# A change to a kernel

A Trainium2 kernel in Tile for eight cores. Each change is traced through the code before it is run; then its result is given, and at the end why.

## The kernel

This version passes the check below.

~~~python
import numpy as np
import ml_dtypes
from concourse import mybir
import concourse.bass as bass
BF = mybir.dt.bfloat16
F32 = mybir.dt.float32
F16 = mybir.dt.float16
ACT = mybir.ActivationFunctionType
ALU = mybir.AluOpType
AX = mybir.AxisListType
SQ8 = float(1.0 / np.sqrt(8.0))
EPS = 1e-5
def input_shard_spec():
    s = ("core_a", "core_b", "hbm")
    return {"x": (s, None, None), "ctx_1024": (s, None, None)}
def _consts():
    p = np.arange(128)
    ident = np.eye(128, dtype=np.float32)
    blk = ((p[:, None] // 8) == (p[None, :] // 8)).astype(np.float32)
    mask4 = (((p[:, None] // 8) % 4) == np.arange(4)[None, :]).astype(np.float32)
    cb = np.concatenate([ident, blk], axis=1).astype(ml_dtypes.bfloat16)
    cf = np.concatenate([ident, mask4], axis=1).astype(np.float32)
    return cb, cf
def kernel(tc, ins, outs):
    nc = tc.nc
    x, ctx = ins["x"], ins["ctx_1024"]
    out = outs[0]
    cb_np, cf_np = _consts()
    cb_d = nc.inline_tensor(cb_np, name="cb_tab")
    cf_d = nc.inline_tensor(cf_np, name="cf_tab")
    from contextlib import ExitStack
    es = ExitStack()
    cst = es.enter_context(tc.sbuf_pool(name="cst", bufs=1))
    wk2 = es.enter_context(tc.sbuf_pool(name="wk2", bufs=2))
    wk4 = es.enter_context(tc.sbuf_pool(name="wk4", bufs=4))
    ps_s = es.enter_context(tc.psum_pool(name="ps_s", bufs=3))
    ps_m = es.enter_context(tc.psum_pool(name="ps_m", bufs=1))
    def T(shape, dt, name):
        return cst.tile(shape, dt, name=name)
    x_sb = T([128, 4, 128], BF, "x_sb")
    ctx_sb = T([128, 4, 128], BF, "ctx_sb")
    blk_sb = T([128, 128], BF, "blk_sb")
    idf_sb = T([128, 128], F32, "idf_sb")
    mask4 = T([128, 4], F32, "mask4")
    wq_sb = T([128, 16, 8], BF, "wq_sb")
    wk_sb = T([128, 16, 8], BF, "wk_sb")
    wv_sb = T([128, 16, 8], BF, "wv_sb")
    bv_sb = T([128, 128], BF, "bv_sb")
    wo_sb = T([128, 128], BF, "wo_sb")
    xwo_sb = T([128, 128], BF, "xwo_sb")
    xw8 = T([8, 3, 8], BF, "xw8")
    w1_sb = T([128, 4, 128], BF, "w1_sb")
    b1_sb = T([128, 4], BF, "b1_sb")
    w2_sb = T([128, 512], BF, "w2_sb")
    b2_sb = T([128, 128], BF, "b2_sb")
    rows = T([128, 3, 128], BF, "rows")
    E0 = T([128, 512], BF, "E0")
    idb_t = T([128, 128], BF, "idb")
    idb = idb_t[:]
    idf = idf_sb[:]
    blk = blk_sb[:]
    PE_, ACT_, DVE_, POOL_, SP_ = (mybir.EngineType.PE, mybir.EngineType.Activation, mybir.EngineType.DVE,
                                   mybir.EngineType.Pool, mybir.EngineType.SP)
    def psb(shape, dt, name):
        return ps_s.tile(shape, dt, name=name, tag="s")
    M = [ps_m.tile([128, 512], F32, name=f"M{i}") for i in range(2)]
    def bfv(i, lo, n):
        return M[i][:, lo:lo + n // 2].bitcast(BF)
    ms = tc.manual_schedule(engines={PE_, ACT_, DVE_, POOL_, SP_})
    ms.__enter__()
    xr = x[:, :, :].rearrange("b t d -> t b d")
    nc.sync.dma_start(x_sb[:, 0:1, :], xr[:, 0:1, :])
    nc.sync.dma_start(wq_sb[:], ins["L0_attn_wq"][:, :, :].rearrange("h d e -> d h e"))
    nc.sync.dma_start(wk_sb[:], ins["L0_attn_wk"][:, :, :].rearrange("h d e -> d h e"))
    nc.sync.dma_start(x_sb[:, 1:4, :], xr[:, 1:4, :])
    nc.sync.dma_start(wv_sb[:], ins["L0_attn_wv"][:, :, :].rearrange("h d e -> d h e"))
    nc.sync.dma_start(bv_sb[:], ins["L0_attn_bv"][:, :, :].rearrange("h o e -> (h o e)").partition_broadcast(128))
    nc.sync.dma_start(wo_sb[:], ins["L0_attn_wo"][:, :])
    nc.sync.dma_start(ctx_sb[:], ctx[:, :, :].rearrange("b t d -> t b d"))
    nc.sync.dma_start(xw8[:, 0, :], ins["L0_xattn_Wk"][:, :])
    nc.sync.dma_start(xw8[:, 1, :], ins["L0_xattn_Wq"][:, :])
    nc.sync.dma_start(xw8[:, 2, :], ins["L0_xattn_Wv"][:, :])
    nc.sync.dma_start(blk_sb[:], cb_d[:, 128:256])
    nc.sync.dma_start(xwo_sb[:], ins["L0_xattn_Wo"][:, :])
    nc.sync.dma_start(w1_sb[:], ins["L0_ffn_W1"][:, :].rearrange("(c p) d -> p c d", p=128))
    nc.sync.dma_start(w2_sb[:], ins["L0_ffn_W2"][:, :])
    nc.sync.dma_start(idf_sb[:], cf_d[:, 0:128])
    nc.sync.dma_start(b1_sb[:], ins["L0_ffn_b1"][:].rearrange("(c p) -> p c", p=128))
    nc.sync.dma_start(b2_sb[:], ins["L0_ffn_b2"][:].partition_broadcast(128))
    warm = T([128, 1], F32, "warm")
    nc.vector.memset(warm[:], 0.0)
    nc.vector.memset(E0[:], 0.0)
    nc.vector.memset(E0[0:1, :], 1.0)
    nc.vector.memset(rows[:], 0.0)
    wdump = T([128, 1], F32, "wdump")
    nc.scalar.activation(wdump[:], warm[:], ACT.Exp)
    nc.gpsimd.memset(idb, 0.0)
    nc.gpsimd.affine_select(out=idb, in_=idb, compare_op=ALU.not_equal, fill=1.0, base=0,
                            pattern=[[-1, 128]], channel_multiplier=1)
    nc.gpsimd.dma_start(mask4[:], cf_d[:, 128:132])
    for i, nm in enumerate(("L0_attn_bq", "L0_attn_bk")):
        nc.gpsimd.dma_start(rows[0:1, i, :], ins[nm][:, :, :].rearrange("h o e -> o (h e)"))
    nc.gpsimd.dma_start(rows[0:1, 2, :], ins["L0_attn_bo"][:].unsqueeze(0))
    nhalf = T([128, 4], F32, "nhalf")
    nc.gpsimd.memset(nhalf[:], -0.5)
    eps4 = T([128, 4], F32, "eps4")
    nc.gpsimd.memset(eps4[:], EPS)
    V9 = T([128, 4, 16, 9], BF, "V9")
    C9 = T([128, 4, 16, 9], BF, "C9")
    nc.gpsimd.memset(V9[:, :, :, 8:9], 1.0)
    nc.gpsimd.memset(C9[:, :, :, 8:9], 1.0)
    r255 = T([1, 128], F32, "r255")
    nc.gpsimd.memset(r255[:], 1.0 / 255.0)
    r127 = T([2, 128], F32, "r127")
    nc.gpsimd.memset(r127[:], 1.0 / 127.0)
    neg = T([128, 512], F16, "neg")
    nc.gpsimd.memset(neg[:], -1536.0)
    c1536 = T([128, 1], F32, "c1536")
    nc.gpsimd.memset(c1536[:], 1536.0)
    wq2 = wq_sb[:].rearrange("p h e -> p (h e)")
    wk2_ = wk_sb[:].rearrange("p h e -> p (h e)")
    wv2 = wv_sb[:].rearrange("p h e -> p (h e)")
    xT = T([128, 512], BF, "xT")
    Qm = T([128, 4, 512], BF, "Qm")
    QT = T([128, 384], BF, "QT")
    KT = T([128, 512], BF, "KT")
    woT = T([128, 128], BF, "woT")
    ua = psb([128, 2, 512], F32, "ua")
    ub = psb([128, 2, 512], F32, "ub")
    uc = psb([128, 2, 512], F32, "uc")
    nwarm = [0]
    def filler(t, n):
        for _ in range(n):
            nc.tensor.matmul(t, E0[:, 0:128], E0[:, :], start=True, stop=True)
    filler(uc[:, 0, :], 5)
    b0 = slice(0, 128)
    x0T_ps = bfv(0, 0, 128)
    nc.tensor.transpose(x0T_ps, x_sb[:, 0, :], idb)
    nc.vector.tensor_copy(xT[:, b0], x0T_ps)
    nc.tensor.matmul(ua[:, 0, b0], rows[:, 0, :], E0[:, b0], start=True, stop=False)
    nc.tensor.matmul(ua[:, 0, b0], wq2, xT[:, b0], start=False, stop=True)
    for j in range(2):
        nc.vector.tensor_scalar(Qm[:, j, b0], ua[:, 0, b0], mask4[:, j:j + 1], None, ALU.mult)
    for j in range(2, 4):
        nc.scalar.activation(Qm[:, j, b0], ua[:, 0, b0], ACT.Copy, scale=mask4[:, j:j + 1])
    nc.tensor.matmul(ua[:, 1, b0], rows[:, 1, :], E0[:, b0], start=True, stop=False)
    nc.tensor.matmul(ua[:, 1, b0], wk2_, xT[:, b0], start=False, stop=True)
    nc.vector.tensor_copy(KT[:, b0], ua[:, 1, b0])
    KKm = T([128, 4, 512], BF, "KKm")
    x1 = T([128, 4, 128], BF, "x1")
    x1T = T([128, 4, 128], BF, "x1T")
    x2 = T([128, 4, 128], F32, "x2")
    x2b = T([128, 4, 128], F32, "x2b")
    stat = T([128, 2, 4], F32, "stat")
    wo2T = T([128, 128], BF, "wo2T")
    PT, units, On, OT, Ysb, rd, mv, rs = {}, {}, {}, {}, {}, {}, {}, {}
    def S(k):
        n, u = k // 2, k % 2
        t = units[k] = psb([128, 2, 4, 128], F32, "sc")
        bs = slice(128 * (n % 4), 128 * (n % 4) + 128)
        if n < 4:
            for g in (2 * u, 2 * u + 1):
                r = slice(32 * g, 32 * g + 32)
                nc.tensor.matmul(t[:, g % 2], KT[r, bs], Qm[r, :, bs], start=True, stop=True, tile_position=(32 * g, 0))
        else:
            for j in range(4):
                for g in (2 * u, 2 * u + 1):
                    r = slice(32 * g, 32 * g + 32)
                    nc.tensor.matmul(t[:, g % 2, j, :], KKm[r, j, bs], x1T[r, n - 4, :], start=True, stop=True,
                                     tile_position=(32 * g, 0))
    def Ex(k):
        n, u = k // 2, k % 2
        if u == 0:
            PT[n] = wk2.tile([128, 2, 8, 128], BF, name="PT", tag="PT")
        nc.scalar.activation(PT[n][:, u].rearrange("p h q -> p (h q)"),
                             units[k][:].rearrange("p a h q -> p (a h q)"), ACT.Exp, scale=SQ8)
    def AV(n):
        Vn = V9 if n < 4 else C9
        for h in range(16):
            nc.tensor.matmul(M[n % 2][:, 9 * h:9 * h + 9], PT[n][:, h // 8, h % 8, :], Vn[:, n % 4, h, :],
                             start=True, stop=True)
    def onorm(n):
        O = M[n % 2][:, 0:144].rearrange("p (h e) -> p h e", e=9)
        rd[n] = wk2.tile([128, 16], F32, name="rd", tag="rd")
        nc.vector.reciprocal(rd[n][:], O[:, :, 8])
        On[n] = wk2.tile([128, 16, 8], BF, name="On", tag="On")
        nc.vector.tensor_tensor(On[n][:], O[:, :, 0:8], rd[n][:].unsqueeze(2).to_broadcast([128, 16, 8]), ALU.mult)
    def OTt(n):
        nc.tensor.transpose(bfv(n % 2, 144, 128), On[n][:].rearrange("p h e -> p (h e)"), idb)
    def OTc(n):
        OT[n] = wk2.tile([128, 128], BF, name="OT", tag="OT")
        nc.vector.tensor_copy(OT[n][:], bfv(n % 2, 144, 128))
    def WO(n):
        Y = M[n % 2][:, 208:336]
        if n < 4:
            nc.tensor.matmul(Y, E0[:, 0:128], rows[:, 2, :], start=True, stop=False)
            nc.tensor.matmul(Y, xT[:, 128 * n:128 * n + 128], idb, start=False, stop=False)
            nc.tensor.matmul(Y, OT[n][:], woT[:], start=False, stop=True)
        else:
            nc.tensor.matmul(Y, x1T[:, n - 4, :], idb, start=True, stop=False)
            nc.tensor.matmul(Y, OT[n][:], wo2T[:], start=False, stop=True)
    def bn(n):
        Y = M[n % 2][:, 208:336]
        st = wk2.tile([128, 6], F32, name="st", tag="st")
        nc.vector.bn_stats(st[:], Y)
        mv[n] = wk2.tile([128, 2], F32, name="mv", tag="mv")
        nc.vector.bn_aggr(mv[n][:], st[:])
        ve = wk2.tile([128, 1], F32, name="ve", tag="ve")
        nc.gpsimd.tensor_tensor(ve[:], mv[n][:, 1:2], eps4[:, 0:1], ALU.add)
        rs[n] = wk2.tile([128, 1], F32, name="rs", tag="rs")
        nc.gpsimd.tensor_tensor(rs[n][:], ve[:], nhalf[:, 0:1], ALU.pow)
    def ycopy(n):
        Ysb[n] = wk2.tile([128, 128], F32, name="Ysb", tag="Ysb")
        nc.vector.tensor_copy(Ysb[n][:], M[n % 2][:, 208:336])
    def lnorm(n):
        if n < 4:
            nc.vector.tensor_scalar(x1[:, n, :], Ysb[n][:], mv[n][:, 0:1], rs[n][:, 0:1], ALU.subtract, ALU.mult)
        else:
            b = n - 4
            nc.vector.tensor_scalar(x2[:, b, :], Ysb[n][:], mv[n][:, 0:1], rs[n][:, 0:1], ALU.subtract, ALU.mult)
            nc.vector.tensor_reduce(stat[:, 0, b:b + 1], x2[:, b, :], AX.X, ALU.max)
            nc.vector.tensor_reduce(stat[:, 1, b:b + 1], x2[:, b, :], AX.X, ALU.min, negate=True)
            nc.gpsimd.tensor_tensor(x2b[:, b, :], x2[:, b, :], b2_sb[:], ALU.add)
    def xTt(n):
        nc.tensor.transpose(bfv(n % 2, 336, 128), x1[:, n, :], idb)
    def xTc(n):
        nc.vector.tensor_copy(x1T[:, n, :], bfv(n % 2, 336, 128))
    def rest_qk():
        for b in range(1, 4):
            nc.tensor.transpose(ub[:, 0, 0:192].bitcast(BF)[:, 128 * (b - 1):128 * b], x_sb[:, b, :], idb)
        nc.vector.tensor_copy(xT[:, 128:512], ub[:, 0, 0:192].bitcast(BF))
        nc.tensor.matmul(uc[:, 0, 0:384], rows[:, 0, :], E0[:, 0:384], start=True, stop=False)
        nc.tensor.matmul(uc[:, 0, 0:384], wq2, xT[:, 128:512], start=False, stop=True)
        nc.tensor.matmul(uc[:, 1, 0:384], rows[:, 1, :], E0[:, 0:384], start=True, stop=False)
        nc.tensor.matmul(uc[:, 1, 0:384], wk2_, xT[:, 128:512], start=False, stop=True)
        nc.vector.tensor_copy(QT[:], uc[:, 0, 0:384])
        for j in range(4):
            nc.vector.tensor_scalar(Qm[:, j, 128:256], QT[:, 0:128], mask4[:, j:j + 1], None, ALU.mult)
        nc.vector.tensor_copy(KT[:, 128:512], uc[:, 1, 0:384])
        for j in range(4):
            nc.gpsimd.tensor_scalar(Qm[:, j, 256:512], QT[:, 128:384], mask4[:, j:j + 1], 0.0, ALU.mult, ALU.add)
    def v_side():
        for b in range(4):
            nc.tensor.matmul(M[1][:, 128 * b:128 * b + 128], xT[:, 128 * b:128 * b + 128], wv2, start=True, stop=True)
        bvb = bv_sb[:].rearrange("p (h e) -> p h e", e=8)
        for b in range(4):
            nc.vector.tensor_tensor(V9[:, b, :, 0:8], M[1][:, 128 * b:128 * b + 128].rearrange("p (h e) -> p h e", e=8),
                                    bvb, ALU.add)
    def wo_side():
        nc.tensor.transpose(bfv(0, 0, 128), wo_sb[:], idb)
        nc.vector.tensor_copy(woT[:], bfv(0, 0, 128))
    cT = T([128, 512], BF, "cT")
    w8 = T([8, 3, 16, 8], BF, "w8")
    id8 = T([8, 16, 8], BF, "id8")
    BDM = T([128, 128], BF, "BDM")
    BDv = T([128, 128], BF, "BDv")
    KKT = T([128, 512], BF, "KKT")
    xwoT = T([128, 128], BF, "xwoT")
    r2 = lambda ap: ap.rearrange("p h e -> p (h e)")
    bc = lambda ap, n: ap.unsqueeze(1).to_broadcast([8, n, 8])
    def c_side_pool():
        nc.gpsimd.tensor_copy(id8[:], bc(idb[0:8, 0:8], 16))
        for i in range(3):
            nc.gpsimd.tensor_copy(w8[:, i], bc(xw8[:, i, :], 16))
        for b in range(4):
            nc.gpsimd.tensor_copy(C9[:, b, :, 0:8], ctx_sb[:, b, :].rearrange("p (h e) -> p h e", e=8))
    def c_side1():
        for b in range(4):
            nc.tensor.transpose(bfv(1, 0, 512)[:, 128 * b:128 * b + 128], ctx_sb[:, b, :], idb)
        nc.vector.tensor_copy(cT[:], bfv(1, 0, 512))
        nc.tensor.matmul(M[1][:, 256:384], r2(w8[:, 0]), r2(w8[:, 1]), start=True, stop=True)
        nc.tensor.matmul(M[1][:, 384:512], r2(id8[:]), r2(w8[:, 2]), start=True, stop=True)
        nc.vector.tensor_tensor(BDM[:], M[1][:, 256:384], blk, ALU.mult)
        nc.vector.tensor_tensor(BDv[:], M[1][:, 384:512], blk, ALU.mult)
    def c_side2():
        nc.tensor.matmul(M[1][:], BDM[:], cT[:], start=True, stop=True)
        nc.vector.tensor_copy(KKT[:], M[1][:])
        for j in range(4):
            nc.gpsimd.tensor_scalar(KKm[:, j, 0:256], KKT[:, 0:256], mask4[:, j:j + 1], 0.0, ALU.mult, ALU.add)
    def c_side3():
        for j in range(4):
            nc.gpsimd.tensor_scalar(KKm[:, j, 256:512], KKT[:, 256:512], mask4[:, j:j + 1], 0.0, ALU.mult, ALU.add)
    def xwo_1():
        nc.tensor.transpose(bfv(0, 0, 128), xwo_sb[:], idb)
        nc.vector.tensor_copy(xwoT[:], bfv(0, 0, 128))
    def xwo_2():
        nc.tensor.matmul(M[0][:, 0:128], BDv[:], xwoT[:], start=True, stop=True)
        nc.vector.tensor_copy(wo2T[:], M[0][:, 0:128])
    wm = T([128, 2], F32, "wm")
    wmm = T([2, 1], F32, "wmm")
    wmd = T([2, 2], F32, "wmd")
    sw = T([128, 2], F32, "sw")
    isw = T([128, 2], F32, "isw")
    b1f = T([128, 4], F32, "b1f")
    wsrc = (w1_sb[:].rearrange("p c d -> p (c d)"), w2_sb[:])
    wqa = [T([128, 512], F16, f"wqa{i}") for i in range(2)]
    wqq = [T([128, 512], BF, f"wqq{i}") for i in range(2)]
    wqT = [T([128, 4, 128], BF, f"wqT{i}") for i in range(2)]
    def wq_max(i):
        nc.vector.tensor_reduce(wm[:, i:i + 1], wsrc[i], AX.X, ALU.max, apply_absolute_value=True)
    def wq_s1():
        nc.tensor.transpose(M[1][0:2, 384:512], wm[:], idf)
        nc.vector.tensor_reduce(wmm[:], M[1][0:2, 384:512], AX.X, ALU.max)
        nc.vector.tensor_scalar(wmd[:], idf[0:2, 0:2], wmm[:, 0:1], None, ALU.mult)
    def wq_s2():
        nc.tensor.matmul(M[0][:, 400:402], r127[:], wmd[:], start=True, stop=True)
        nc.vector.tensor_scalar(sw[:], M[0][:, 400:402], 1e-8, None, ALU.max)
        nc.vector.reciprocal(isw[:], sw[:])
    def wq_a(i):
        nc.gpsimd.tensor_scalar(wqa[i][:], wsrc[i], isw[:, i:i + 1], 1536.0, ALU.mult, ALU.add)
    def wq_b(i):
        nc.vector.tensor_scalar(wqa[i][:], wqa[i][:], 1536.0 + 127.0, 1536.0 - 127.0, ALU.min, ALU.max)
    def wq_c(i):
        nc.gpsimd.tensor_scalar(wqq[i][:], wqa[i][:], -1536.0, 1.0, ALU.add, ALU.mult)
    def wq_t(i):
        for c in range(4):
            nc.tensor.transpose(bfv(i, 0, 512)[:, 128 * c:128 * c + 128], wqq[i][:, 128 * c:128 * c + 128], idb)
        nc.vector.tensor_copy(wqT[i][:].rearrange("p c d -> p (c d)"), bfv(i, 0, 512))
    def b1cast():
        nc.vector.tensor_copy(b1f[:], b1_sb[:])
    side = {
        0: [v_side, wo_side],
        1: [c_side1, c_side2],
        2: [xwo_1, xwo_2, c_side3, b1cast],
        3: [lambda: wq_max(0)],
        4: [lambda: wq_max(1)],
        5: [wq_s1],
        6: [wq_s2, lambda: wq_a(0), lambda: wq_a(1)],
        7: [lambda: wq_b(0), lambda: wq_c(0)],
        8: [lambda: wq_b(1), lambda: wq_c(1)],
    }
    S(0)
    S(1)
    rest_qk()
    c_side_pool()
    for n in range(0, 11):
        if n < 8:
            Ex(2 * n)
            Ex(2 * n + 1)
        pa, pb, pc = n - 1, n - 2, n - 3
        if 0 <= pa < 8:
            AV(pa)
        if 0 <= pc < 4:
            xTt(pc)
        if 0 <= pb < 8:
            bn(pb)
        if 0 <= pc < 4:
            xTc(pc)
        if 0 <= pa < 8:
            onorm(pa)
        if 2 * n + 2 < 16:
            S(2 * n + 2)
            S(2 * n + 3)
        if 0 <= pb < 8:
            ycopy(pb)
        if 0 <= pa < 8:
            OTt(pa)
            OTc(pa)
            WO(pa)
        if 0 <= pb < 8:
            lnorm(pb)
        for f in side.get(n, ()):
            f()
    wq_t(0)
    wq_t(1)
    w1T, w2T = wqT
    ms.__exit__(None, None, None)
    def pm(shape, dt, name):
        return psb(shape, dt, name)
    x2T_ps = psb([128, 512], F32, "x2T_ps")
    for b in range(4):
        nc.tensor.transpose(x2T_ps[:, 128 * b:128 * b + 128], x2[:, b, :], idf)
    def allreduce_max(st2, k):
        t_ps = psb([1, 2, 128], F32, f"gt_ps{k}")
        for i in range(2):
            nc.tensor.transpose(t_ps[:, i, :], st2[:, i:i + 1], idf)
        mine = T([1, 2], F32, f"gmine{k}")
        nc.vector.tensor_reduce(mine[:], t_ps[:], AX.X, ALU.max)
        every = T([1, 8, 2], F32, f"gevery{k}")
        with tc.collective(replica_groups=[list(range(8))], shared_outs=[every[:]], sems=1) as cc:
            inc = cc.remote_dma_broadcast_einops(every[:], mine[:], remote_sem=cc.sems[0], repeat="R p f -> S p R f")
            cc.wait_inc(cc.sems[0], inc, acquire=[every[:]])
        g_ps = psb([128, 8, 2], F32, f"g_ps{k}")
        nc.tensor.matmul(g_ps[:].rearrange("p r s -> p (r s)"), r255[:], every[:].rearrange("p r s -> p (r s)"), start=True, stop=True)
        g = T([128, 2], F32, f"g{k}")
        nc.vector.tensor_reduce(g[:], g_ps[:].rearrange("p r s -> p s r"), AX.X, ALU.max)
        s = T([128, 1], F32, f"s{k}")
        nc.vector.tensor_scalar(s[:], g[:, 0:1], g[:, 1:2], 1e-8, ALU.add, ALU.max)
        inv = T([128, 1], F32, f"inv{k}")
        nc.vector.reciprocal(inv[:], s[:])
        z = T([128, 1], F32, f"z{k}")
        nc.vector.tensor_scalar(z[:], g[:, 1:2], inv[:, 0:1], 255.0, ALU.mult, ALU.mult)
        z2 = T([128, 1], F32, f"z2{k}")
        nc.vector.tensor_scalar(z2[:], z[:], 0.0, 255.0, ALU.max, ALU.min)
        z16 = T([128, 1], F16, f"z16{k}")
        nc.vector.tensor_scalar(z16[:], z2[:], 1536.0, None, ALU.add)
        lo = T([128, 2], F32, f"lo{k}")
        nc.vector.tensor_scalar(lo[:, 0:1], z16[:], -1.0, 3072.0, ALU.mult, ALU.add)
        nc.vector.tensor_scalar(lo[:, 1:2], z16[:], -1.0, 3072.0 + 255.0, ALU.mult, ALU.add)
        sx = T([128, 1], F32, f"sx{k}")
        nc.vector.tensor_scalar(sx[:], s[:], sw[:, k:k + 1], None, ALU.mult)
        return inv, lo, sx
    st1 = T([128, 2], F32, "st1")
    nc.vector.tensor_reduce(st1[:], stat[:], AX.X, ALU.max)
    inv, lo, sx = allreduce_max(st1, 0)
    xa = T([128, 512], F16, "xa")
    nc.scalar.activation(xa[:], x2T_ps[:], ACT.Identity, bias=c1536[:, 0:1], scale=inv[:, 0:1])
    xq = T([128, 512], F16, "xq")
    nc.vector.tensor_scalar(xq[:], xa[:], lo[:, 0:1], lo[:, 1:2], ALU.max, ALU.min)
    h = T([128, 4, 512], BF, "h")
    mx = T([128, 512], BF, "mx")
    mn = T([128, 512], BF, "mn")
    for c in range(4):
        if c % 2 == 0:
            hp = psb([128, 2, 512], F32, "h_ps")
        nc.tensor.matmul(hp[:, c % 2, :], w1T[:, c, :], neg[:], start=True, stop=False)
        nc.tensor.matmul(hp[:, c % 2, :], w1T[:, c, :], xq[:], start=False, stop=True)
        nc.scalar.activation(h[:, c, :], hp[:, c % 2, :], ACT.Gelu, bias=b1f[:, c:c + 1], scale=sx[:, 0:1])
        if c == 1:
            nc.vector.tensor_tensor(mx[:], h[:, 0, :], h[:, 1, :], ALU.max)
            nc.vector.tensor_tensor(mn[:], h[:, 0, :], h[:, 1, :], ALU.min)
        elif c > 1:
            nc.vector.tensor_tensor(mx[:], mx[:], h[:, c, :], ALU.max)
            nc.vector.tensor_tensor(mn[:], mn[:], h[:, c, :], ALU.min)
    st2 = T([128, 2], F32, "st2")
    nc.vector.tensor_reduce(st2[:, 0:1], mx[:], AX.X, ALU.max)
    nc.vector.tensor_reduce(st2[:, 1:2], mn[:], AX.X, ALU.min, negate=True)
    inv2, lo2, sx2 = allreduce_max(st2, 1)
    ha = T([128, 4, 512], F16, "ha")
    hq = T([128, 4, 512], F16, "hq")
    o_ps = pm([128, 4, 128], F32, "o_ps")
    for c in range(4):
        if c % 2 == 0:
            nc.vector.tensor_scalar(ha[:, c, :], h[:, c, :], inv2[:, 0:1], 1536.0, ALU.mult, ALU.add)
        else:
            nc.scalar.activation(ha[:, c, :], h[:, c, :], ACT.Identity, bias=c1536[:, 0:1], scale=inv2[:, 0:1])
        nc.vector.tensor_scalar(hq[:, c, :], ha[:, c, :], lo2[:, 0:1], lo2[:, 1:2], ALU.max, ALU.min)
    for t in range(4):
        for c in range(4):
            nc.tensor.matmul(o_ps[:, t, :], neg[:, 0:128], w2T[:, c, :], start=(c == 0), stop=False)
        for c in range(4):
            nc.tensor.matmul(o_ps[:, t, :], hq[:, c, 128 * t:128 * t + 128], w2T[:, c, :], start=False, stop=(c == 3))
    y = T([128, 4, 128], BF, "y")
    for t in range(4):
        pre = wk2.tile([128, 128], F32, name="pre", tag="pre")
        nc.vector.scalar_tensor_tensor(pre[:], o_ps[:, t, :], sx2[:, 0:1], x2b[:, t, :], ALU.mult, ALU.add)
        st = wk2.tile([128, 6], F32, name="st", tag="st")
        nc.vector.bn_stats(st[:], pre[:])
        mv = wk2.tile([128, 2], F32, name="mv", tag="mv")
        nc.vector.bn_aggr(mv[:], st[:])
        ve = wk2.tile([128, 1], F32, name="ve", tag="ve")
        nc.gpsimd.tensor_tensor(ve[:], mv[:, 1:2], eps4[:, 0:1], ALU.add)
        rs = wk2.tile([128, 1], F32, name="rs", tag="rs")
        nc.gpsimd.tensor_tensor(rs[:], ve[:], nhalf[:, 0:1], ALU.pow)
        nc.vector.tensor_scalar(y[:, t, :], pre[:], mv[:, 0:1], rs[:, 0:1], ALU.subtract, ALU.mult)
    ally = T([128, 8, 512], BF, "ally")
    with tc.collective(replica_groups=[list(range(8))], shared_outs=[ally[:]], sems=1) as cc:
        inc = cc.remote_dma_broadcast_einops(ally[:], y[:].rearrange("p t d -> p (t d)"), remote_sem=cc.sems[0], repeat="R p f -> S p R f")
        cc.wait_inc(cc.sems[0], inc, acquire=[ally[:]])
    nc.sync.dma_start(out[:, :, :].rearrange("rb t d -> t rb d"), ally[:].rearrange("p r (b d) -> p (r b) d", b=4))
    es.close()
~~~

## The check

Each version is built for the chip and then run in the instruction-level simulator with its race detector on. The run must end, and the outputs must be finite and agree with the reference within bounds. A version can fail by a data race, a semaphore race, a deadlock, NaN or inf, wrong values, a read of memory that it has not written, or a refusal by the build. The simulator fills memory that was never written with NaN and refuses most reads of bytes that still belong to an earlier tile. Tile gives a tile its slot at its first write; tiles of one tag take their slots in the order in which the code first writes them, while other ready work may be reordered; a deadlock over slots is found when the kernel is built.

## Change 1, to the kernel above

~~~diff
--- before.py
+++ after.py
@@ -53,7 +53,9 @@
     b1_sb = T([128, 4], BF, "b1_sb")
     w2_sb = T([128, 512], BF, "w2_sb")
     b2_sb = T([128, 128], BF, "b2_sb")
-    rows = T([128, 3, 128], BF, "rows")
+    rows = T([128, 2, 128], BF, "rows")
+    bo_sb = T([128, 128], BF, "bo_sb")
+    xb = T([128, 4, 128], F32, "xb")
     E0 = T([128, 512], BF, "E0")
     idb_t = T([128, 128], BF, "idb")
     idb = idb_t[:]
@@ -68,14 +70,18 @@
         return M[i][:, lo:lo + n // 2].bitcast(BF)
     ms = tc.manual_schedule(engines={PE_, ACT_, DVE_, POOL_, SP_})
     ms.__enter__()
+    nc.vector.memset(rows[:], 0.0)
     xr = x[:, :, :].rearrange("b t d -> t b d")
     nc.sync.dma_start(x_sb[:, 0:1, :], xr[:, 0:1, :])
     nc.sync.dma_start(wq_sb[:], ins["L0_attn_wq"][:, :, :].rearrange("h d e -> d h e"))
     nc.sync.dma_start(wk_sb[:], ins["L0_attn_wk"][:, :, :].rearrange("h d e -> d h e"))
+    for i, nm in enumerate(("L0_attn_bq", "L0_attn_bk")):
+        nc.sync.dma_start(rows[0:1, i, :], ins[nm][:, :, :].rearrange("h o e -> o (h e)"))
     nc.sync.dma_start(x_sb[:, 1:4, :], xr[:, 1:4, :])
     nc.sync.dma_start(wv_sb[:], ins["L0_attn_wv"][:, :, :].rearrange("h d e -> d h e"))
     nc.sync.dma_start(bv_sb[:], ins["L0_attn_bv"][:, :, :].rearrange("h o e -> (h o e)").partition_broadcast(128))
     nc.sync.dma_start(wo_sb[:], ins["L0_attn_wo"][:, :])
+    nc.sync.dma_start(bo_sb[:], ins["L0_attn_bo"][:].partition_broadcast(128))
     nc.sync.dma_start(ctx_sb[:], ctx[:, :, :].rearrange("b t d -> t b d"))
     nc.sync.dma_start(xw8[:, 0, :], ins["L0_xattn_Wk"][:, :])
     nc.sync.dma_start(xw8[:, 1, :], ins["L0_xattn_Wq"][:, :])
@@ -90,17 +96,12 @@
     warm = T([128, 1], F32, "warm")
     nc.vector.memset(warm[:], 0.0)
     nc.vector.memset(E0[:], 0.0)
-    nc.vector.memset(E0[0:1, :], 1.0)
-    nc.vector.memset(rows[:], 0.0)
+    nc.vector.memset(E0[0:1, 0:384], 1.0)
     wdump = T([128, 1], F32, "wdump")
     nc.scalar.activation(wdump[:], warm[:], ACT.Exp)
     nc.gpsimd.memset(idb, 0.0)
     nc.gpsimd.affine_select(out=idb, in_=idb, compare_op=ALU.not_equal, fill=1.0, base=0,
                             pattern=[[-1, 128]], channel_multiplier=1)
-    nc.gpsimd.dma_start(mask4[:], cf_d[:, 128:132])
-    for i, nm in enumerate(("L0_attn_bq", "L0_attn_bk")):
-        nc.gpsimd.dma_start(rows[0:1, i, :], ins[nm][:, :, :].rearrange("h o e -> o (h e)"))
-    nc.gpsimd.dma_start(rows[0:1, 2, :], ins["L0_attn_bo"][:].unsqueeze(0))
     nhalf = T([128, 4], F32, "nhalf")
     nc.gpsimd.memset(nhalf[:], -0.5)
     eps4 = T([128, 4], F32, "eps4")
@@ -125,27 +126,32 @@
     QT = T([128, 384], BF, "QT")
     KT = T([128, 512], BF, "KT")
     woT = T([128, 128], BF, "woT")
-    ua = psb([128, 2, 512], F32, "ua")
-    ub = psb([128, 2, 512], F32, "ub")
+    ua = psb([128, 128], F32, "ua")
+    ub = psb([128, 128], F32, "ub")
     uc = psb([128, 2, 512], F32, "uc")
-    nwarm = [0]
-    def filler(t, n):
+    def filler(t, n, w=512):
         for _ in range(n):
-            nc.tensor.matmul(t, E0[:, 0:128], E0[:, :], start=True, stop=True)
+            nc.tensor.matmul(t[:, 0:w], E0[:, 384:512], E0[:, 0:w], start=True, stop=True)
     filler(uc[:, 0, :], 5)
     b0 = slice(0, 128)
-    x0T_ps = bfv(0, 0, 128)
-    nc.tensor.transpose(x0T_ps, x_sb[:, 0, :], idb)
-    nc.vector.tensor_copy(xT[:, b0], x0T_ps)
-    nc.tensor.matmul(ua[:, 0, b0], rows[:, 0, :], E0[:, b0], start=True, stop=False)
-    nc.tensor.matmul(ua[:, 0, b0], wq2, xT[:, b0], start=False, stop=True)
-    for j in range(2):
-        nc.vector.tensor_scalar(Qm[:, j, b0], ua[:, 0, b0], mask4[:, j:j + 1], None, ALU.mult)
-    for j in range(2, 4):
-        nc.scalar.activation(Qm[:, j, b0], ua[:, 0, b0], ACT.Copy, scale=mask4[:, j:j + 1])
-    nc.tensor.matmul(ua[:, 1, b0], rows[:, 1, :], E0[:, b0], start=True, stop=False)
-    nc.tensor.matmul(ua[:, 1, b0], wk2_, xT[:, b0], start=False, stop=True)
-    nc.vector.tensor_copy(KT[:, b0], ua[:, 1, b0])
+    b1 = slice(128, 256)
+    b13 = slice(128, 512)
+    nc.tensor.transpose(bfv(0, 0, 128), x_sb[:, 0, :], idb)
+    nc.vector.tensor_copy(xT[:, b0], bfv(0, 0, 128))
+    nc.vector.tensor_reduce(mask4[:], idb.rearrange("p (g j e) -> p j g e", g=4, j=4), AX.XY, ALU.add)
+    filler(uc[:, 0, :], 2)
+    nc.tensor.matmul(ua[:], wq2, xT[:, b0], start=True, stop=False)
+    nc.tensor.matmul(ua[:], rows[:, 0, :], E0[:, b0], start=False, stop=True)
+    nc.tensor.matmul(ub[:], wk2_, xT[:, b0], start=True, stop=False)
+    nc.tensor.matmul(ub[:], rows[:, 1, :], E0[:, b0], start=False, stop=True)
+    def qmask(o, src):
+        nc.vector.tensor_tensor(o, src.unsqueeze(1).to_broadcast([128, 4, 128]),
+                                mask4[:].unsqueeze(2).to_broadcast([128, 4, 128]), ALU.mult)
+    qmask(Qm[:, :, b0], ua[:])
+    nc.scalar.activation(KT[:, b0], ub[:], ACT.Copy)
+    for b in range(1, 4):
+        nc.tensor.transpose(bfv(1, 0, 384)[:, 128 * (b - 1):128 * b], x_sb[:, b, :], idb)
+    nc.vector.tensor_copy(xT[:, b13], bfv(1, 0, 384))
     KKm = T([128, 4, 512], BF, "KKm")
     x1 = T([128, 4, 128], BF, "x1")
     x1T = T([128, 4, 128], BF, "x1T")
@@ -191,61 +197,58 @@
         OT[n] = wk2.tile([128, 128], BF, name="OT", tag="OT")
         nc.vector.tensor_copy(OT[n][:], bfv(n % 2, 144, 128))
     def WO(n):
-        Y = M[n % 2][:, 208:336]
-        if n < 4:
-            nc.tensor.matmul(Y, E0[:, 0:128], rows[:, 2, :], start=True, stop=False)
-            nc.tensor.matmul(Y, xT[:, 128 * n:128 * n + 128], idb, start=False, stop=False)
-            nc.tensor.matmul(Y, OT[n][:], woT[:], start=False, stop=True)
-        else:
-            nc.tensor.matmul(Y, x1T[:, n - 4, :], idb, start=True, stop=False)
-            nc.tensor.matmul(Y, OT[n][:], wo2T[:], start=False, stop=True)
+        nc.tensor.matmul(M[n % 2][:, 208:336], OT[n][:], (woT if n < 4 else wo2T)[:], start=True, stop=True)
     def bn(n):
-        Y = M[n % 2][:, 208:336]
+        Ysb[n] = wk2.tile([128, 128], F32, name="Ysb", tag="Ysb")
+        resid = xb[:, n, :] if n < 4 else x1[:, n - 4, :]
+        nc.vector.tensor_tensor(Ysb[n][:], M[n % 2][:, 208:336], resid, ALU.add)
         st = wk2.tile([128, 6], F32, name="st", tag="st")
-        nc.vector.bn_stats(st[:], Y)
+        nc.vector.bn_stats(st[:], Ysb[n][:])
         mv[n] = wk2.tile([128, 2], F32, name="mv", tag="mv")
         nc.vector.bn_aggr(mv[n][:], st[:])
         ve = wk2.tile([128, 1], F32, name="ve", tag="ve")
         nc.gpsimd.tensor_tensor(ve[:], mv[n][:, 1:2], eps4[:, 0:1], ALU.add)
         rs[n] = wk2.tile([128, 1], F32, name="rs", tag="rs")
         nc.gpsimd.tensor_tensor(rs[n][:], ve[:], nhalf[:, 0:1], ALU.pow)
-    def ycopy(n):
-        Ysb[n] = wk2.tile([128, 128], F32, name="Ysb", tag="Ysb")
-        nc.vector.tensor_copy(Ysb[n][:], M[n % 2][:, 208:336])
-    def lnorm(n):
         if n < 4:
-            nc.vector.tensor_scalar(x1[:, n, :], Ysb[n][:], mv[n][:, 0:1], rs[n][:, 0:1], ALU.subtract, ALU.mult)
+            nc.gpsimd.tensor_scalar(x1[:, n, :], Ysb[n][:], mv[n][:, 0:1], rs[n][:, 0:1], ALU.subtract, ALU.mult)
         else:
             b = n - 4
-            nc.vector.tensor_scalar(x2[:, b, :], Ysb[n][:], mv[n][:, 0:1], rs[n][:, 0:1], ALU.subtract, ALU.mult)
-            nc.vector.tensor_reduce(stat[:, 0, b:b + 1], x2[:, b, :], AX.X, ALU.max)
-            nc.vector.tensor_reduce(stat[:, 1, b:b + 1], x2[:, b, :], AX.X, ALU.min, negate=True)
-            nc.gpsimd.tensor_tensor(x2b[:, b, :], x2[:, b, :], b2_sb[:], ALU.add)
+            mm = wk2.tile([128, 2], F32, name="mm", tag="mm")
+            nc.vector.tensor_reduce(mm[:, 0:1], Ysb[n][:], AX.X, ALU.max)
+            nc.vector.tensor_reduce(mm[:, 1:2], Ysb[n][:], AX.X, ALU.min)
+            mms[n] = mm
+    def stats2(n):
+        b = n - 4
+        mm = mms[n]
+        nc.vector.tensor_scalar(stat[:, :, b], mm[:], mv[n][:, 0:1], rs[n][:, 0:1], ALU.subtract, ALU.mult)
+        eng = nc.gpsimd if n < 7 else nc.vector
+        eng.tensor_scalar(x2[:, b, :], Ysb[n][:], mv[n][:, 0:1], rs[n][:, 0:1], ALU.subtract, ALU.mult)
+        nc.gpsimd.tensor_tensor(x2b[:, b, :], x2[:, b, :], b2_sb[:], ALU.add)
+    mms = {}
     def xTt(n):
         nc.tensor.transpose(bfv(n % 2, 336, 128), x1[:, n, :], idb)
     def xTc(n):
         nc.vector.tensor_copy(x1T[:, n, :], bfv(n % 2, 336, 128))
     def rest_qk():
-        for b in range(1, 4):
-            nc.tensor.transpose(ub[:, 0, 0:192].bitcast(BF)[:, 128 * (b - 1):128 * b], x_sb[:, b, :], idb)
-        nc.vector.tensor_copy(xT[:, 128:512], ub[:, 0, 0:192].bitcast(BF))
-        nc.tensor.matmul(uc[:, 0, 0:384], rows[:, 0, :], E0[:, 0:384], start=True, stop=False)
-        nc.tensor.matmul(uc[:, 0, 0:384], wq2, xT[:, 128:512], start=False, stop=True)
-        nc.tensor.matmul(uc[:, 1, 0:384], rows[:, 1, :], E0[:, 0:384], start=True, stop=False)
-        nc.tensor.matmul(uc[:, 1, 0:384], wk2_, xT[:, 128:512], start=False, stop=True)
-        nc.vector.tensor_copy(QT[:], uc[:, 0, 0:384])
+        nc.tensor.matmul(M[0][:, 0:384], wq2, xT[:, b13], start=True, stop=False)
+        nc.tensor.matmul(M[0][:, 0:384], rows[:, 0, :], E0[:, 0:384], start=False, stop=True)
+        nc.tensor.matmul(M[1][:, 0:384], wk2_, xT[:, b13], start=True, stop=False)
+        nc.tensor.matmul(M[1][:, 0:384], rows[:, 1, :], E0[:, 0:384], start=False, stop=True)
+        qmask(Qm[:, :, b1], M[0][:, 0:128])
+        nc.vector.tensor_copy(KT[:, b13], M[1][:, 0:384])
+    def q_side():
+        nc.vector.tensor_copy(QT[:, 0:256], M[0][:, 128:384])
         for j in range(4):
-            nc.vector.tensor_scalar(Qm[:, j, 128:256], QT[:, 0:128], mask4[:, j:j + 1], None, ALU.mult)
-        nc.vector.tensor_copy(KT[:, 128:512], uc[:, 1, 0:384])
-        for j in range(4):
-            nc.gpsimd.tensor_scalar(Qm[:, j, 256:512], QT[:, 128:384], mask4[:, j:j + 1], 0.0, ALU.mult, ALU.add)
-    def v_side():
+            nc.gpsimd.tensor_scalar(Qm[:, j, 256:512], QT[:, 0:256], mask4[:, j:j + 1], 0.0, ALU.mult, ALU.add)
+    def v_side_pe():
         for b in range(4):
             nc.tensor.matmul(M[1][:, 128 * b:128 * b + 128], xT[:, 128 * b:128 * b + 128], wv2, start=True, stop=True)
-        bvb = bv_sb[:].rearrange("p (h e) -> p h e", e=8)
+    def v_side():
+        bvb = bv_sb[:].rearrange("p (h e) -> p h e", e=8).unsqueeze(1)
         for b in range(4):
             nc.vector.tensor_tensor(V9[:, b, :, 0:8], M[1][:, 128 * b:128 * b + 128].rearrange("p (h e) -> p h e", e=8),
-                                    bvb, ALU.add)
+                                    bv_sb[:].rearrange("p (h e) -> p h e", e=8), ALU.add)
     def wo_side():
         nc.tensor.transpose(bfv(0, 0, 128), wo_sb[:], idb)
         nc.vector.tensor_copy(woT[:], bfv(0, 0, 128))
@@ -263,23 +266,25 @@
         for i in range(3):
             nc.gpsimd.tensor_copy(w8[:, i], bc(xw8[:, i, :], 16))
         for b in range(4):
+            nc.gpsimd.tensor_tensor(xb[:, b, :], x_sb[:, b, :], bo_sb[:], ALU.add)
+    def c9_pool():
+        for b in range(4):
             nc.gpsimd.tensor_copy(C9[:, b, :, 0:8], ctx_sb[:, b, :].rearrange("p (h e) -> p h e", e=8))
     def c_side1():
         for b in range(4):
             nc.tensor.transpose(bfv(1, 0, 512)[:, 128 * b:128 * b + 128], ctx_sb[:, b, :], idb)
-        nc.vector.tensor_copy(cT[:], bfv(1, 0, 512))
         nc.tensor.matmul(M[1][:, 256:384], r2(w8[:, 0]), r2(w8[:, 1]), start=True, stop=True)
         nc.tensor.matmul(M[1][:, 384:512], r2(id8[:]), r2(w8[:, 2]), start=True, stop=True)
+    def c_side1b():
+        nc.vector.tensor_copy(cT[:], bfv(1, 0, 512))
         nc.vector.tensor_tensor(BDM[:], M[1][:, 256:384], blk, ALU.mult)
         nc.vector.tensor_tensor(BDv[:], M[1][:, 384:512], blk, ALU.mult)
     def c_side2():
         nc.tensor.matmul(M[1][:], BDM[:], cT[:], start=True, stop=True)
+    def c_side2b():
         nc.vector.tensor_copy(KKT[:], M[1][:])
-        for j in range(4):
-            nc.gpsimd.tensor_scalar(KKm[:, j, 0:256], KKT[:, 0:256], mask4[:, j:j + 1], 0.0, ALU.mult, ALU.add)
-    def c_side3():
-        for j in range(4):
-            nc.gpsimd.tensor_scalar(KKm[:, j, 256:512], KKT[:, 256:512], mask4[:, j:j + 1], 0.0, ALU.mult, ALU.add)
+    def c_side3(j):
+        nc.vector.tensor_scalar(KKm[:, j, :], KKT[:], mask4[:, j:j + 1], None, ALU.mult)
     def xwo_1():
         nc.tensor.transpose(bfv(0, 0, 128), xwo_sb[:], idb)
         nc.vector.tensor_copy(xwoT[:], bfv(0, 0, 128))
@@ -318,16 +323,28 @@
         nc.vector.tensor_copy(wqT[i][:].rearrange("p c d -> p (c d)"), bfv(i, 0, 512))
     def b1cast():
         nc.vector.tensor_copy(b1f[:], b1_sb[:])
-    side = {
-        0: [v_side, wo_side],
-        1: [c_side1, c_side2],
-        2: [xwo_1, xwo_2, c_side3, b1cast],
+    def wqb_c(i):
+        wq_b(i)
+        wq_c(i)
+    mid_ = {
+        0: [v_side_pe, q_side, v_side, wo_side],
+        1: [c_side1, c_side1b],
+        2: [xwo_1, lambda: c_side3(2), lambda: c_side3(3)],
+        3: [],
+        4: [],
+        5: [wq_s1],
+        6: [wq_s2],
+    }
+    end_ = {
+        0: [c9_pool],
+        1: [c_side2, c_side2b, lambda: c_side3(0), lambda: c_side3(1)],
+        2: [xwo_2, b1cast],
         3: [lambda: wq_max(0)],
         4: [lambda: wq_max(1)],
-        5: [wq_s1],
-        6: [wq_s2, lambda: wq_a(0), lambda: wq_a(1)],
-        7: [lambda: wq_b(0), lambda: wq_c(0)],
-        8: [lambda: wq_b(1), lambda: wq_c(1)],
+        5: [],
+        6: [lambda: wq_a(0), lambda: wq_a(1)],
+        7: [lambda: wqb_c(0)],
+        8: [lambda: wqb_c(1)],
     }
     S(0)
     S(1)
@@ -351,15 +368,15 @@
         if 2 * n + 2 < 16:
             S(2 * n + 2)
             S(2 * n + 3)
-        if 0 <= pb < 8:
-            ycopy(pb)
+        if 4 <= pb < 8:
+            stats2(pb)
+        for f in mid_.get(n, ()):
+            f()
         if 0 <= pa < 8:
             OTt(pa)
             OTc(pa)
             WO(pa)
-        if 0 <= pb < 8:
-            lnorm(pb)
-        for f in side.get(n, ()):
+        for f in end_.get(n, ()):
             f()
     wq_t(0)
     wq_t(1)
@@ -401,7 +418,8 @@
         nc.vector.tensor_scalar(sx[:], s[:], sw[:, k:k + 1], None, ALU.mult)
         return inv, lo, sx
     st1 = T([128, 2], F32, "st1")
-    nc.vector.tensor_reduce(st1[:], stat[:], AX.X, ALU.max)
+    nc.vector.tensor_reduce(st1[:, 0:1], stat[:, 0, :], AX.X, ALU.max)
+    nc.vector.tensor_reduce(st1[:, 1:2], stat[:, 1, :], AX.X, ALU.min, negate=True)
     inv, lo, sx = allreduce_max(st1, 0)
     xa = T([128, 512], F16, "xa")
     nc.scalar.activation(xa[:], x2T_ps[:], ACT.Identity, bias=c1536[:, 0:1], scale=inv[:, 0:1])
~~~

### Trace

1. Hunks in order.
 - `rows` shrinks to [128,2,128]; `bo_sb` and `xb` are new.
 - The `rows` memset moves to the front of VectorE; the bq/bk loads move to `nc.sync`; a broadcast bo load is added.
 - `E0` row 0 becomes ones in columns 0:384 only; the `mask4` DMA goes.
 - `ua` and `ub` shrink to [128,128]; the filler takes zero weights; `mask4` is computed; Q masking becomes one `tensor_tensor`; KT block 0 is copied on ScalarE; the x transposes use M[1].
 - `WO` becomes one matmul; the residual is added in `bn`; `ycopy` and `lnorm` become the tail of `bn` plus `stats2`, with new tag "mm".
 - `rest_qk` uses M[0] and M[1]; `q_side` and `v_side_pe` are split out.
 - The context helpers are split; `c_side3(j)` moves to VectorE.
 - `side` becomes `mid_` and `end_`; `mid_` runs before `OTt`.
 - `stat` row 1 now holds plain minima, negated in `st1`.

2. Names. `ycopy`, `lnorm` and `side` have no remaining callers. `rows[:, 2, :]` occurred only in the old `WO`. `mms = {}` follows the functions that close over it but runs before the loop calls them. `b1 = slice(128, 256)` collides with nothing, since the later names are `b1_sb`, `b1f` and `b1cast`. `bvb` is left unused, which is harmless.

3. Could the moved DMAs need a cast, which the Trainium skill allows only on the GpSimd path? The targets are BF. bv, b1, b2, wq and x already go through `nc.sync` into BF tiles. No line prints the dtype of bq, bk and bo, so the sibling biases are evidence rather than proof. The access pattern `"h o e -> o (h e)"` is unchanged, and the bo broadcast has the form of the b2 load. A residual doubt stays here.

4. `rows`: VectorE's `memset(rows[:], 0.0)` is written before the two DMAs into `rows[0:1, i, :]`, so Tile records a write-after-write and SP waits. The memset is VectorE's first instruction and waits on nothing. Partitions 1 to 127 are therefore zero, and the product with `E0` yields only the bias from partition 0.

5. `E0`: the whole tile is zeroed, then `E0[0:1, 0:384]` is set. Uses are `E0[:, 384:512]` (zeros, filler weights), `E0[:, 0:w]` with w=512, `E0[:, b0]` and `E0[:, 0:384]`. The bias uses never touch a zero column of row 0.

6. `mask4`: column c of `idb` splits as 32g + 8j + e with e of 8. `"p j g e"` reduced over XY gives [128,4], where entry (p,j) is 1 exactly when (p//8)%4 == j. That equals the old table. The output is F32, so low-precision accumulation does not arise. `idb` is made on Pool before this read in the code, so a wait is generated. The reduce precedes `qmask` on VectorE.

7. Operands of `qmask`: `src.unsqueeze(1)` broadcasts [128,128] over four j, and `mask4[:].unsqueeze(2)` broadcasts over 128. One input is PSUM and the other SBUF, which meets the limit of one PSUM tensor input. `Qm[:, :, b0]` is [128,4,128], matching.

8. PSUM slots, tag "s", 3 slots of two banks, plus M[0] and M[1]: eight banks. First writes run uc (filler), ua, ub, then `S(0)`. `S(0)` takes uc's slot, whose only users were fillers on TensorE before it. `S(1)` takes ua's slot after `qmask` reads it; that `qmask` does not depend on `S(1)`. `S(2)` at n=0 takes ub's slot after the ScalarE copy into KT, queued ahead of `Ex(0)`. `S(3)` needs `Ex(0)`, issued before it. No cycle forms.

9. M banks before the loop. Transposes of blocks 1 to 3 fill `bfv(1, 0, 384)`, that is M[1] columns 0:192, and are copied to `xT[:, b13]`. `rest_qk` then writes M[0][:, 0:384] after the x0 copy, and M[1][:, 0:384] after the xT copy. Each accumulation is two adjacent matmuls on one region with `start` only on the first, so no other `first_mm` intervenes.

10. Trip n=0. `S(2)` reads `Qm[:, :, 128:256]` and `KT[:, 128:256]`, both written in `rest_qk`. `v_side_pe` overwrites M[1] after the KT copy in code order. `q_side` reads M[0][:, 128:384], blocks 2 and 3, into `QT[:, 0:256]`, and Pool writes `Qm[:, j, 256:512]` from it: 256 columns each. Only then does `wo_side` write M[0][:, 0:64]. `S(4)` at n=1 finds its Qm written.

11. Trip n=1. `AV(0)` and `onorm(0)` use M[0]. `c_side1` fills M[1] columns 0:256 with transposes, then 256:384 and 384:512 with matmuls, before cT is copied. Could the later `start=True` spoil the transposes? The PSUM page says `first_mm` clears bits, not data, so cT reads intact values. `OTt(0)` and `WO(0)` write M[0], untouched by these helpers. `c_side2` overwrites M[1] after BDM, BDv and cT are read.

12. Trip n=2. `bn(0)` reads M[0][:, 208:336], written by `WO(0)` at n=1; `end_[1]` touched M[1] only. `xwo_1` writes M[0][:, 0:64] after `bn(0)`, while `AV(1)` output sits in M[1]. `xwo_2` at the end writes M[0] columns 0:128, consumed before `AV(2)`. KKm is complete for all four j by here; its first read is `S(8)` at n=3.

13. Trips n=5 and 6. `wq_s1` now runs before `OTt(4)` and uses M[1]; pa=4 is in M[0], and `bn(3)` has already read M[1]. `wq_s2` writes M[0][:, 400:402]; pa=5 is in M[1] and `bn(4)` is done. `wq_a` follows at the end, so `isw` exists.

14. Residual and normalisation. `xb` is x plus bo, written on Pool in `c_side_pool`, long before `bn(0)`. Pool operands (`x_sb`, `bo_sb`, `Ysb`, `mv`, `rs`) are all SBUF, as the engine requires. For n≥4 the residual `x1[:, n - 4, :]` was written four trips earlier. `xTt(0)` at n=3 reads x1 from n=2, and `xTc(0)` precedes `S(8)` in that trip.

15. Are the statistics still equal? `(max - mean) * rs` with positive rs is the maximum of x2, and likewise the minimum. `stat[:, :, b]` and `mm[:]` are both [128,2]. `st1` column 1 takes the minimum with `negate=True`, restoring the old sign. x2 is written for n=4..7 at trips 6..9, before the final transposes.

16. Two-buffer tags: Ysb, mv, rs and mm of trip n are last read in the same trip by `bn` or `stats2`, so their slots free without waiting on later work. C9 is filled by `c9_pool` at n=0 and first read by `AV(4)` at n=5.

17. Weighing: no ordering, value or slot fault appeared. The riskiest new access is the M[0]/M[1] sharing at n=0, closed by `0: [v_side_pe, q_side, v_side, wo_side]`, which puts the QT copy before `wo_side`. Remaining doubts are a builder rule on the XY reduce and the unprinted bias dtypes. The forecast is a pass.

Verdict before the run: it passes the check (chance of passing: 86 in 100).

### Result

The version passed the check.

## Why change 1 passed

A near version read memory that it had not written, or went out of bounds:

~~~text
concourse.bass_interp.WorkerFailure: Worker process crashed during simulation: 1 (exit code 1), 2 (exit code 1), 3 (exit code 1), 4 (exit code 1), 5 (exit code 1), 6 (exit code 1), 7 (exit code 1), 8 (exit code 1)
Worker 1 raised RuntimeError: Attempt to read data for sbuf tensor KKm_210 (id: 42) accessed memory that's uninitialized
(The other workers' errors are in this exception's `raised`, and on stderr.)
~~~

From that version to this one:

~~~diff
--- before.py
+++ after.py
@@ -71,4 +71,5 @@
     ms = tc.manual_schedule(engines={PE_, ACT_, DVE_, POOL_, SP_})
     ms.__enter__()
+    nc.vector.memset(rows[:], 0.0)
     xr = x[:, :, :].rearrange("b t d -> t b d")
     nc.sync.dma_start(x_sb[:, 0:1, :], xr[:, 0:1, :])
@@ -96,5 +97,4 @@
     nc.vector.memset(warm[:], 0.0)
     nc.vector.memset(E0[:], 0.0)
-    nc.vector.memset(rows[:], 0.0)
     nc.vector.memset(E0[0:1, 0:384], 1.0)
     wdump = T([128, 1], F32, "wdump")
@@ -330,6 +330,6 @@
         0: [v_side_pe, q_side, v_side, wo_side],
         1: [c_side1, c_side1b],
-        2: [xwo_1],
-        3: [lambda: c_side3(2), lambda: c_side3(3)],
+        2: [xwo_1, lambda: c_side3(2), lambda: c_side3(3)],
+        3: [],
         4: [],
         5: [wq_s1],
~~~

The change fills KKm by four calls of `c_side3(j)`, one for each j over all columns. In each trip up to n=6 the loop calls `S(2 * n + 2)` before `for f in mid_.get(n, ()):`. At n=3 that call is `S(8)`, which reads `KKm[r, j, bs]` for j = 0 to 3.

The passing version writes j=0 and j=1 in `end_[1]` and j=2 and j=3 in `2: [xwo_1, lambda: c_side3(2), lambda: c_side3(3)]`. All four are therefore written, in code order, before `S(8)`. The near version had `3: [lambda: c_side3(2), lambda: c_side3(3)]`, so they came after `S(8)` in the same trip. Tile takes dependencies from traced accesses, and a read traced before its writer gets no edge to it. The message names `KKm_210` as uninitialized; the read is likely the j=2 matmul of `S(8)`, since j=0 and j=1 were already written.

The rule is from the code, confirmed by the message: the call order of writer and reader decides. The near version also cleared `rows` after its two bias loads, which would wipe them. The message does not concern that, and its effect on the outputs was not run. The pass settles nothing about the chip.

The trace in hindsight. Step 12 decided it: "KKm is complete for all four j by here; its first read is `S(8)` at n=3", which recounts correctly. Step 14 adds the other operand, with `xTc(0)` before `S(8)`. Step 4 closes the `rows` order. 

Step 17 ranks the M[0]/M[1] sharing at n=0 as riskiest, while the near version broke at KKm, a place step 12 had closed in one short sentence. Step 3 rested on unprinted dtypes of bq, bk and bo; the passing build settles that doubt, and the one in step 17 about the XY reduce.

To carry over. When helpers that fill a tile are rescheduled between slots of a software-pipelined loop, find the trip that first reads the tile and where in that trip the read is called; a writer placed later in the same trip is too late.
